# A change to a kernel

A Trainium2 kernel in raw Bass. Each change is traced through the code before it is run; then its result is given, and at the end why.

## The inputs

From the reference program:

~~~python
kernel_name = 'mk_hybrid_d1_jaxref_r4_1cff83'
~~~

The reference program's inputs, by name, type and shape:

~~~text
L0_attn_a_x: float32 [8, 1024, 256]
L0_attn_a_Wq: float32 [256, 256]
L0_attn_a_Wk: float32 [256, 256]
L0_attn_a_Wv: float32 [256, 256]
L0_attn_a_Wo: float32 [256, 256]
L0_attn_b_Wq: float32 [256, 256]
L0_attn_b_bq: float32 [256]
L0_attn_b_Wk: float32 [256, 256]
L0_attn_b_bk: float32 [256]
L0_attn_b_Wv: float32 [256, 256]
L0_attn_b_bv: float32 [256]
L0_attn_b_Wo: float32 [256, 256]
L0_attn_b_bo: float32 [256]
L0_ffn_wf: float32 [256, 256]
L0_ffn_uf: float32 [256, 256]
L0_ffn_bf: float32 [256]
L0_ffn_wi: float32 [256, 256]
L0_ffn_ui: float32 [256, 256]
L0_ffn_bi: float32 [256]
L0_ffn_wc: float32 [256, 256]
L0_ffn_uc: float32 [256, 256]
L0_ffn_bc: float32 [256]
L0_ffn_wo: float32 [256, 256]
L0_ffn_uo: float32 [256, 256]
L0_ffn_bo: float32 [256]
L0_ffn_in_c: float32 [256]
~~~

## The kernel

This version passes the check below. Parts that the changes do not touch are left out, as marked.

~~~python
from contextlib import ExitStack
import concourse.bass as bass
from concourse import mybir
F32 = mybir.dt.float32
BF16 = mybir.dt.bfloat16
I32 = mybir.dt.int32
ALU = mybir.AluOpType
ACT = mybir.ActivationFunctionType
AX = mybir.AxisListType
P = 128
B, T, D = 8, 1024, 256
H = 16
HD = D // H
NT = T // P
KT = D // P
CH = 512
HV = HD + 1
SLOT = 64
# ... lines 19 to 36 left out
HEADS = 4
GROUP = HEADS * NU
GROUPS = H // HEADS
# ... lines 40 to 46 left out
C_BQ, C_BK, C_BF, C_BI, C_BC, C_IN = (2 * n for n in range(6))
SPLIT = ((0, 0), (0, 1), (1, 0))
class Counts:
# ... lines 50 to 54 left out
    def at(self, end):
        return end[1]
    def next(self, name, n=1):
        return self.at(self.later(name, n))
# ... lines 59 to 69 left out
for phase in (1, 2):
    for stage in range(-2, B + 1):
        if 0 <= stage + 1 < B:
            TURNS.append((phase, "ln1", stage + 1))
        if 1 <= stage:
            TURNS += [(phase, "o", stage - 1), (phase, "ln2", stage - 1)]
NORMS = []
for phase in (1, 2):
    for stage in range(-2, B + 1):
        if 1 <= stage:
            NORMS.append((phase, "ln2", stage - 1))
# ... lines 81 to 86 stand in the diff
    n = NORMS.index((phase, which, b))
    return KT * (TURNS.index(NORMS[n - 1]) + 1) if n else 0
def mixer_kernel(nc, x, weights, cols, rows, key_rows, masks, out):
    with ExitStack() as ctx:
        def sb(name, shape, dt):
            return ctx.enter_context(nc.sbuf_tensor(name, shape, dt))
        def ps(name, shape, dt):
# ... lines 94 to 100 stand in the diff
            "sp_log", "phi_done", "q_split", "own_full", "own_taken", "kt_full", "kt_in", "sum_full", "sum_taken",
            "pv_done", "heads_ready", "heads_turned",
            "pk_low", "pk_sent0", "pk_sent1", "pk_sent2", "pk_sent3", "pk_in0", "pk_in1", "pk_in2",
# ... lines 104 to 110 left out
        for phase in (1, 2):
# ... lines 112 to 116 left out
        x1_dram = nc.dram_tensor("x_after_attention", (B, T, D), F32, kind="Internal").ap()
        x2_dram = nc.dram_tensor("x_after_ffn", (B, T, D), F32, kind="Internal").ap()
        xw_dram = nc.dram_tensor("x_times_wo", (B, T, D), F32, kind="Internal").ap()
        W = [sb(f"w_{part}", [P, 12, KT, D], BF16) for part in ("high", "low")]
        XA = sb("x_for_attention", [P, NT, D], F32)
        XR = sb("x_residual", [P, NT, D], F32)
        XN = sb("ln", [P, NT, D], F32)
        XL = sb("ln_low", [P, NT, D], BF16)
        ON = sb("attention_out", [P, NT, D], F32)
        OL = sb("attention_out_low", [P, NT, D], BF16)
        XI = sb("ffn_h", [P, 2, 2 * D], F32)
        XW = sb("x_wo_out", [P, 2, 2 * D], F32)
        XT1 = [sb(f"ln1_turned_{part}", [P, KT, T], BF16) for part in ("high", "low")]
        XT2 = [sb(f"ln2_turned_{part}", [P, KT, T], BF16) for part in ("high", "low")]
        VB = sb("values", [P, NT, H * HV], F32)
        QK = sb("qk_block", [P, 2, T], F32)
        QKP = [sb(f"qk_{part}", [P, 2, T], BF16) for part in ("high", "low")]
# ... lines 134 to 141 left out
        CS = sb("state_doubled", [P, KT, T], F32)
        CP = [sb(f"state_{part}", [P, KT, T], BF16) for part in ("high", "low")]
        TG = sb("gate_tanhs", [P, 3, CH], F32)
        CU = sb("state_part_of_h", [P, NT, D], F32)
        ST = sb("ln_stats", [P, NT, 6], F32)
        MV = sb("ln_mean_var", [P, 2, NT, 2], F32)
        VE = sb("ln_var_eps", [P, NT], F32)
        NY = sb("ln_newton", [P, NT], F32)
        RS = sb("ln_rstd", [P, 2, NT], F32)
        COL = sb("feature_vectors", [P, 12], F32)
        ROW = sb("row_vectors", [P, 3, D], F32)
# ... lines 153 to 157 left out
        own = sb("mask_own_head", [P, GH * HV], BF16)
        even_odd = sb("mask_even_odd", [P, 2], F32)
# ... lines 160 to 165 stand in the diff
        KSF = KS[:, :, :].rearrange("p a b -> p (a b)").bitcast(F32)
        PRF = PR[:, :, :].rearrange("p a b -> p (a b)")
        CUF = CU[:, :, :].rearrange("p a b -> p (a b)")
        QH = [[[by_head_block(PRF[:, n * KT * T:(n + 1) * KT * T])[:, e, :] for e in range(KT)] for n in range(2)],
              [[QKP[e][:, :, :].rearrange("p a b -> p (a b)").bitcast(F32) for e in range(KT)],
               [by_head_block(CUF)[:, e, :] for e in range(KT)]]]
        KF = [by_head_block(QSF[:, 0:KT * T]), by_head_block(KSF[:, 0:KT * T])]
# ... lines 173 to 178 stand in the diff
            columns = columns.bitcast(F32) if t.dtype == BF16 else columns
            return [columns[:, n * KT * CH:(n + 1) * KT * CH] for n in range(columns.shape[1] // (KT * CH))]
        qs_halves, ks_halves, pr_halves = halves_of(QS), halves_of(KS), halves_of(PR)
        FX = [halves_of(XA), halves_of(VB), [halves_of(t)[0] for t in QKP], pr_halves[0:2], pr_halves[4:6],
              ks_halves[0:2], halves_of(ON), halves_of(XR)]
        FW = [halves_of(QK), [halves_of(t)[0] for t in (XI, OL)], [halves_of(t)[0] for t in XT1], pr_halves[2:4], qs_halves[0:2],
              [MIX[:, n * KT * CH:(n + 1) * KT * CH] for n in range(2)], [qs_halves[2], ks_halves[2]], halves_of(XN)]
        G = [ps(f"general_{n}", [P, CH], F32) for n in range(2)]
        SB = [ps(f"scores_{n}", [P, CH], F32) for n in range(2)]
        TB = [ps(f"turned_scores_{n}", [P, CH], F32) for n in range(2)]
        OB = [ps(f"out_of_heads_{n}", [P, CH], F32) for n in range(2)]
# ... lines 190 to 193 left out
        general_of = {"act": [], "dve": []}
        def tokens(t, b):
# ... lines 196 to 203 stand in the diff
            return [t[:, r % 2, :] for t in QKP]
        def batch_in(b):
            return 0 <= b < B
# ... lines 207 to 212 left out
        def upper_of(t, k):
            return flat(t[:, :, :]).bitcast(BF16).rearrange("p (n d) -> p n d", n=NT)[:, :, 2 * P * k + 1:2 * P * (k + 1):2]
        STAGES = range(-2 * BATCH, (B + 1) * BATCH)
        block = ctx.enter_context(nc.Block())
# ... lines 217 to 230 stand in the diff
                for part, at in rows_of:
                    sp.dma_start(dst[:, at:at + HD, :], part_of[part]).then_inc(done, 16)
            def store_xw(b):
                for c in range(4):
                    sp.wait_ge(sem["xw_out"], w.next("xw_out"))
# ... lines 236 to 238 left out
            def load_x(fb):
                if fb:
                    sp.wait_ge(sem["ln_norm1"], 4 * norms_to(1, "ln1", fb - 1))
                sp.dma_start(XA[:, :, :], tokens(x, fb)).then_inc(sem["xa_full1"], 16)
            def load_residual(phase, b):
# ... lines 244 to 250 left out
                    sp.wait_ge(sem["x2_out"], 16 * (b + 1))
                sp.dma_start(XR[:, :, :], tokens(x if phase == 1 else x2_dram, b)).then_inc(sem[f"x2_in{phase}"], 16)
# ... lines 253 to 273 stand in the diff
                else:
                    sp.wait_ge(sem["x2_out"], 16 * fb)
                    sp.wait_ge(sem["ln_norm2"], 4 * norms_to(2, "ln1", fb - 1))
                sp.wait_ge(sem["x3_out1"], 16 * (fb + 1))
                sp.dma_start(XA[:, :, :], tokens(x1_dram, fb)).then_inc(sem["xa_full2"], 16)
# ... lines 279 to 289 left out
            def load_group(gg):
# ... lines 291 to 296 left out
                at, h0 = 2 * (gg % 3), HEADS * (gg % GROUPS)
                for g in range(2):
                    for stack, dram, n in ((QS, q_dram, QROWS), (KS, k_dram, KROWS)):
                        sp.dma_start(stack[SLOT * g:SLOT * g + n, at:at + 2, :],
                                     dram[bb % 2, h0 + g:h0 + HEADS:2, 0:n, :].rearrange("h r t -> r h t")
                                     ).then_inc(sem[f"pk_in{gg % 3}"], 16)
# ... lines 303 to 314 stand in the diff
            def free_for_final(b):
                if b == 0:
                    sp.wait_ge(sem["x2_out"], 16 * B)
                    sp.wait_ge(sem["ln_norm2"], 4 * norms_to(2, "ln1", B - 1))
                    sp.wait_ge(sem["pk_low"], 4 * B)
                elif b == 1:
# ... lines 321 to 323 left out
                    sp.wait_ge(sem["xt_dve"], KT * (TURNS.index((2, "o", B - 1)) + 1))
# ... lines 325 to 334 left out
                elif b == 6:
                    sp.wait_ge(sem["o_low2"], 2 * B)
                    sp.wait_ge(sem["xt_dve"], KT * (TURNS.index((2, "o", B - 1)) + 1))
                elif b == 7:
                    sp.wait_ge(sem["x3_out2"], 16 * B)
                    sp.wait_ge(sem["ln_norm2"], 4 * norms_to(2, "ln2", B - 1))
                    sp.wait_ge(sem["xt_dve"], KT * len(TURNS))
            def by_rows(t, b, half):
                return t[b].rearrange("(p n) d -> p (n d)", p=P)[:, half * KT * CH:(half + 1) * KT * CH]
            def load_final(b):
                free_for_final(b)
                sp.wait_ge(sem["x3_out2"], 16 * (b + 1))
                for n in range(2):
                    sp.wait_ge(sem[f"xw_stored{n}"], 16 + 2 * 16 * (B + b + 1))
# ... lines 349 to 355 stand in the diff
                if batch_in(b + 2):
                    if b + 2:
# ... lines 358 to 381 left out
                if batch_in(b + 2):
                    sp.wait_ge(sem["h_added"], 4 * (b + 3))
                    sp.dma_start(tokens(x2_dram, b + 2), XA[:, :, :]).then_inc(sem["x2_out"], 16)
# ... lines 385 to 398 left out
        def _(pe):
# ... lines 400 to 402 left out
            def drain_general():
                for end in general.rest():
                    pe.wait_ge(sem[end[0]], w.at(end))
            def general_bank(consumer):
                end = general.turn(w.later(consumer))
                if end:
                    pe.wait_ge(sem[end[0]], w.at(end))
                place[0] += 1
                return G[(place[0] - 1) % 2]
            def turn_part(high, low, part, k, bank):
                for n in range(NT):
                    at = slice(k * P, (k + 1) * P)
                    src = low[:, n, at] if part else top(high[:, n, at])
                    mm = pe.transpose(bank[:, :].bitcast(BF16)[:, n * P:(n + 1) * P], src, ident[:, :])
                mm.then_inc(sem[("g_act", "g_dve")[k]], 1)
            def by_feature(bank, m, src, e, c, first=0, last=6):
                todo = [(k, wp, xp) for k in range(KT) for wp, xp in SPLIT]
                for n in range(first, last):
                    k, wp, xp = todo[n]
                    mm = pe.matmul(bank[:, :], W[wp][:, m, k, e * P:(e + 1) * P], src[xp][:, k, c * CH:(c + 1) * CH],
                                   start=(n == 0), stop=(n == 5))
                return mm
            def by_token(bank, m, src, c, tiles=(0, 1), apart=False):
                for n in tiles:
                    t0 = (2 * c + n) * P
                    at = slice(2 * c + n, T, NT) if apart else slice(t0, t0 + P)
                    todo = [(k, xp, wp) for k in range(KT) for xp, wp in SPLIT]
                    for i, (k, xp, wp) in enumerate(todo):
                        mm = pe.matmul(bank[:, n * D:(n + 1) * D], src[xp][:, k, at], W[wp][:, m, k, :],
                                       start=(i == 0), stop=(i == len(todo) - 1))
                return mm
            def gate_piece(unit, bank, first, last):
# ... lines 435 to 437 left out
                todo = [(m, k, wp, xp, src) for m, src in ((wm, XT2), (um, CP)) for k in range(KT) for wp, xp in SPLIT]
                if unit == 0 and first == 0:
                    pe.wait_ge(sem["state_split"], w.next("state_split"))
                for n in range(first, last):
                    m, k, wp, xp, src = todo[n]
                    mm = pe.matmul(bank[:, :], W[wp][:, m, k, e * P:(e + 1) * P], src[xp][:, k, c * CH:(c + 1) * CH],
# ... lines 444 to 446 left out
            def state_part(apart):
                pe.wait_ge(sem["state_split"], w.next("state_split"))
                for c in range(4):
# ... lines 450 to 456 stand in the diff
                return bank
            def own_scores(n):
                b, c = n // NT, n % NT
                if c == 0:
                    pe.wait_ge(sem["phi_done"], 4 * (b + 1))
                    pe.wait_ge(sem["q_split"], KT * (b + 1))
# ... lines 463 to 466 left out
                at = slice(c * P, (c + 1) * P)
                for e in range(KT):
                    for odd in range(2):
                        for i in range(4):
                            rows_ = slice(32 * i, 32 * (i + 1))
                            mm = pe.matmul(STB[i][:, (2 * e + odd) * P:(2 * e + odd + 1) * P], KF[b % 2][rows_, e, at],
                                           QH[b % 2][odd][e][rows_, at], start=True, stop=True)
                mm.then_inc(sem["own_full"], 1)
            def keys_turned(n):
# ... lines 476 to 480 left out
                for e in range(KT):
                    mm = pe.transpose(SB[0][:, e * P:(e + 1) * P], KF[b % 2][:, e, c * P:(c + 1) * P], ident32[:, :])
                mm.then_inc(sem["kt_full"], 1)
            def sum_chunk(n):
# ... lines 485 to 491 left out
                for e in range(KT):
# ... lines 493 to 538 left out
            def masked(bank, pieces, mask, at_end):
                blocks = [first + tiles - 1 if at_end else first
                          for i, k0, tiles, first in pieces if (k0 + tiles == i + 1 if at_end else i == k0)]
                if len(blocks) == 2:
                    step = blocks[1] - blocks[0]
# ... lines 544 to 551 left out
            def attend(s):
                m = s + LEAD
                mx = mask_max = ex = mask_ex = None
                if 0 <= m < STEPS:
                    gg, u, g = m // GROUP, m % GROUP // HEADS, (m % HEADS) ^ 1
                    r, at = 2 * (gg % 3) + g // 2, SLOT * (g % 2)
# ... lines 558 to 560 left out
                    if end:
                        pe.wait_ge(sem[end[0]], w.at(end))
# ... lines 563 to 570 left out
                if 0 <= s < STEPS:
                    gg, ue, g = s // GROUP, s % GROUP // HEADS, s % HEADS
                    r, at = 2 * (gg % 3) + g // 2, SLOT * (g % 2)
# ... lines 574 to 579 left out
                    for n, (j, i0, tiles, first) in enumerate(EXP_UNITS[ue]):
                        ex = pe.matmul(bank_t[:, first * P:(first + tiles) * P],
                                       KS[at:at + KROWS, r, j * P:(j + 1) * P],
                                       QS[at:at + KROWS, r, i0 * P:(i0 + tiles) * P],
# ... lines 584 to 592 left out
            def values_unit(unit):
# ... lines 594 to 600 left out
                for j, i0, tiles, first in EXP_UNITS[u]:
                    half = i0 // 4
                    at = (i0 - 4 * half) * P
                    for g in range(HEADS):
                        h = HEADS * (gg % GROUPS) + g
                        mm = pe.matmul(OB[half][32 * g:32 * g + HV, at:at + tiles * P],
                                       values[:, j, HV * h:HV * (h + 1)],
                                       PR[:, (HEADS * unit + g) % SLOTS, first * P:(first + tiles) * P],
# ... lines 609 to 611 left out
            def turn_max(gg):
                pe.wait_ge(sem["mx_parts"], gg + 1)
                end = scores.turn(w.later("mx_row"))
                if end:
                    pe.wait_ge(sem[end[0]], w.at(end))
# ... lines 617 to 626 left out
            def fill(phase, b, k):
                nb, pb = b + 1, b - 1
                if batch_in(nb):
                    if 1 <= k <= 4:
                        part, n = (k - 1) // 2, (k - 1) % 2
                        if k == 1:
                            pe.wait_ge(sem[f"ln_low{phase}"], 4 * norms_to(phase, "ln1", nb))
                        turn_part(XN, XL, part, n, general_for(("act", "dve")[n], ("xt_act", "xt_dve")[n]))
                    for e, k0 in ((0, 5), (1, 29)):
                        if k0 <= k < k0 + 8:
# ... lines 637 to 642 stand in the diff
                                            3 * piece, 3 * piece + 3)
                            if piece:
                                mm.then_inc(sem["g_act"], 1)
                    for c0, k0 in ((0, 25), (2, 37)):
                        if k0 <= k < k0 + 4:
# ... lines 648 to 653 stand in the diff
                if batch_in(pb):
                    if 13 <= k <= 16:
                        part, n = (k - 13) // 2, (k - 13) % 2
                        if k == 13:
                            pe.wait_ge(sem[f"o_low{phase}"], 2 * (pb + 1))
                        turn_part(ON, OL, part, n, general_for(("act", "dve")[n], ("xt_act", "xt_dve")[n]))
# ... lines 660 to 668 left out
                    if 54 <= k <= 57:
                        part, n = (k - 54) // 2, (k - 54) % 2
                        if k == 54:
                            pe.wait_ge(sem[f"ln_low{phase}"], 4 * norms_to(phase, "ln2", pb))
                        turn_part(XN, XL, part, n, general_for(("act", "dve")[n], ("xt_act", "xt_dve")[n]))
                    if 59 <= k <= 66:
# ... lines 675 to 680 stand in the diff
                        if n:
                            mm.then_inc(sem["g_act"], 1)
# ... lines 683 to 687 left out
            for s in STAGES:
                linear_attention(s)
# ... lines 690 to 696 stand in the diff
                attend(s)
                if kk % HEADS == HEADS - 1 and 0 < s // HEADS <= STEPS // HEADS:
# ... lines 699 to 709 left out
        def _(act):
            w = Counts()
            def step(instruction):
                instruction.then_inc(sem["act_step"], 1)
                act.wait_ge(sem["act_step"], w.next("act_step"))
            def gate_tanh(unit, bank):
                group, g = unit // 3, unit % 3
                if group and g == 0:
                    act.wait_ge(sem["gate_used"], w.next("gate_used"))
                act.wait_ge(sem["g_act"], w.next("g_act"))
                at = (C_BF, C_BI, C_BC)[g] + group % 2
                nc.scalar.activation(TG[:, g, :], bank, ACT.Tanh,
                                     bias=COL[:, at:at + 1], scale=1.0 if g == 2 else 0.5
                                     ).then_inc(sem["gate"], 1)
            def state_high():
                act.wait_ge(sem["gate_used"], w.next("gate_used"))
                nc.scalar.copy(flat(CP[0][:, :, :]), flat(CS[:, :, :])).then_inc(sem["state_high"], 1)
            for c in range(2):
                act.sem_inc(sem[f"xw_stored{c}"], 16)
            act.wait_ge(sem["const_ready"], w.next("const_ready"))
            act.wait_ge(sem["const_stored"], w.next("const_stored", 96))
            def general_in():
                act.wait_ge(sem["g_act"], w.next("g_act"))
                return general_of["act"].pop(0)[:, :]
            def keys_in(n):
# ... lines 735 to 738 left out
                nc.scalar.copy(KB[:, m % 2, :], SB[0][:, 0:D]).then_inc(sem["kt_in"], 1)
            def chunk_heads(n):
                act.wait_ge(sem["pv_done"], n + 1)
                if n:
                    act.wait_ge(sem["o_taken1"], n)
# ... lines 744 to 749 stand in the diff
                    else:
                        act.wait_ge(sem["q_split"], 2 * nb + r // 2)
                nc.scalar.copy(QK[:, r % 2, c * CH:(c + 1) * CH], general_in()).then_inc(sem["pk_raw1"], 1)
            def softplus(nb, r, n):
                if n == 0:
# ... lines 755 to 757 left out
                    step(nc.scalar.activation(U, QK[:, r % 2, :], ACT.Abs))
                elif n == 1:
                    step(nc.scalar.activation(U, U, ACT.Exp, scale=-1.0))
                else:
                    nc.scalar.activation(U, U, ACT.Ln, bias=1.0).then_inc(sem["sp_log"], 1)
            def turned_in(dst, part):
                nc.scalar.copy(dst[part][:, 0, :], general_in().bitcast(BF16)).then_inc(sem["xt_act"], 1)
# ... lines 765 to 781 left out
            def send_max(gg):
                act.wait_ge(sem["mx_row"], gg + 1)
                r = 2 * (gg % 3)
                for g in range(2):
                    for n in range(2):
                        at = 2 * NT * (2 * g + n)
                        act.dma_start(QS[SLOT * g + QROWS + n:SLOT * g + QROWS + n + 1, r:r + 2, :].rearrange(
                            "a r (b c) -> a (r b) c", c=P), MR[at:at + 2 * NT, gg % 2, :]
                            ).then_inc(sem[f"mx_sent{gg % 2}"], 16)
            def qk_in(nb, r, c):
# ... lines 792 to 795 left out
                at = slice(c * CH, (c + 1) * CH)
                src = general_in()
                bias = (C_BK if r % 2 else C_BQ) + r // 2
                nc.scalar.activation(QK[:, r % 2, at], src, ACT.Identity, bias=COL[:, bias:bias + 1])
                nc.scalar.activation(QKP[0][:, r % 2, at], src, ACT.Identity,
                                     bias=COL[:, bias:bias + 1]).then_inc(sem["pk_raw2"], 1)
            def fill(phase, b, k):
                nb, pb, fb = b + 1, b - 1, b + 2
# ... lines 804 to 819 left out
                if batch_in(pb):
# ... lines 821 to 824 left out
                    if k in (61, 63, 65, 67):
                        c = (k - 61) // 2
                        act.wait_ge(sem[f"xw_stored{c % 2}"], w.next(f"xw_stored{c % 2}", 16))
# ... lines 828 to 858 left out
        def _(dve):
            w = Counts()
            place = [0]
            def step(instruction):
                instruction.then_inc(sem["dve_step"], 1)
                dve.wait_ge(sem["dve_step"], w.next("dve_step"))
            def taken_bank():
                dve.wait_ge(sem["g_dve"], w.next("g_dve"))
                place[0] += 1
                return G[(place[0] - 1) % 2][:, :]
            def gates(group):
                e, c = group % 2, group // 2
                dve.wait_ge(sem["gate"], w.next("gate", 3))
                cs = CS[:, e, c * CH:(c + 1) * CH]
                dve.scalar_tensor_tensor(out=TG[:, 0, :], in0=TG[:, 0, :], scalar=1.0, in1=cs,
                                         op0=ALU.add, op1=ALU.mult)
                step(dve.scalar_tensor_tensor(out=TG[:, 1, :], in0=TG[:, 1, :], scalar=1.0, in1=TG[:, 2, :],
                                              op0=ALU.add, op1=ALU.mult))
                dve.scalar_tensor_tensor(out=cs, in0=TG[:, 0, :], scalar=0.5, in1=TG[:, 1, :],
                                         op0=ALU.mult, op1=ALU.add).then_inc(sem["gate_used"], 1)
            def newton(which, n):
                rs = RS[:, which, :]
                if n == 0:
                    for t in range(NT):
                        i = dve.bn_aggr(MV[:, which, t, :], ST[:, t, :])
                    step(i)
                elif n == 1:
                    step(dve.tensor_scalar(VE[:, :], MV[:, which, :, 1], LN_EPS, None, ALU.add))
                elif n == 2:
                    step(dve.tensor_scalar(rs.bitcast(I32), VE[:, :].bitcast(I32), 1, None, ALU.logical_shift_right))
                elif n == 3:
                    step(dve.tensor_scalar(rs.bitcast(I32), rs.bitcast(I32), -1.0, float(0x5F3759DF),
                                           ALU.mult, ALU.add))
                elif n % 3 == 1:
                    step(dve.tensor_tensor(NY[:, :], rs, rs, ALU.mult))
                elif n % 3 == 2:
                    step(dve.scalar_tensor_tensor(out=NY[:, :], in0=NY[:, :], scalar=-0.5, in1=VE[:, :],
                                                  op0=ALU.mult, op1=ALU.mult))
                else:
                    i = dve.scalar_tensor_tensor(out=rs, in0=NY[:, :], scalar=1.5, in1=rs, op0=ALU.add, op1=ALU.mult)
                    step(i)
            NEWTON = 13
            def state_part():
                for c in range(4):
                    bank = taken_bank()
                    for n in range(2):
                        i = dve.tensor_tensor(CU[:, 2 * c + n, :], bank[:, n * D:(n + 1) * D],
                                              ROW[:, 2, :], ALU.add)
                    i.then_inc(sem["cu"], 1)
                dve.wait_ge(sem["cu"], w.next("cu", 4))
            dve.wait_ge(sem["const_in"], w.next("const_in", 64))
# ... lines 910 to 915 left out
            stage = flat(XN[:, 0:3, :])
            for n, t in enumerate((ident, mask_t, mask_s, keep)):
                dve.tensor_copy(t[:, :], stage[:, n * P:(n + 1) * P])
            dve.tensor_copy(ident32[:, :], stage[:, 0:P])
            dve.tensor_copy(own[:, :], stage[:, 4 * P:4 * P + SW])
            for n in range(2):
                dve.tensor_reduce(even_odd[:, n:n + 1], stage[:, 4 * P:4 * P + SW].rearrange(
                    "p (h a v) -> p a h v", a=2, v=HV)[:, n, :, 0], AX.X, ALU.add)
            dve.tensor_scalar(COL[:, C_BQ:C_BQ + 2], COL[:, C_BQ:C_BQ + 2], HD ** -0.5, None, ALU.mult)
            dve.tensor_scalar(COL[:, C_BF:C_BF + 4], COL[:, C_BF:C_BF + 4], 0.5, None, ALU.mult)
# ... lines 926 to 941 stand in the diff
                    step(dve.tensor_copy(high, stage))
                    dve.tensor_tensor(low, stage, high, ALU.subtract).then_inc(sem["w_split"], 1)
            def set_state():
                step(dve.memset(CS[:, :, :], 0.0))
                for k in range(KT):
                    i = dve.tensor_scalar(CS[:, k, :], CS[:, k, :], COL[:, C_IN + k:C_IN + k + 1], None, ALU.add)
                step(i)
# ... lines 949 to 957 stand in the diff
            def turned_in(dst, part):
                dve.tensor_copy(dst[part][:, 1, :], general_in().bitcast(BF16)).then_inc(sem["xt_dve"], 1)
            def own_mask(n, i):
# ... lines 961 to 964 left out
                dve.tensor_tensor(PT[:, i, :].rearrange("p (a b) -> p a b", a=4),
                                  STB[i][:, :].rearrange("p (a b) -> p a b", a=4),
                                  keep[:, :].rearrange("p (a b) -> p a b", a=1).broadcast_to([P, 4, P]),
                                  ALU.mult).then_inc(sem["own_taken"], 1)
            def sum_in(n):
# ... lines 970 to 973 left out
                dve.tensor_tensor(SF[:, m % 2], XB[:, 0:KT * SW].rearrange("p (k v) -> p k v", k=KT),
                                  own[:, :].rearrange("p (k v) -> p k v", k=1).broadcast_to([P, KT, SW]),
                                  ALU.mult).then_inc(sem["sum_taken"], 1)
            def take_chunk(n):
                dve.wait_ge(sem["heads_turned"], n + 1)
                src = SB[1][:, :].rearrange("p (h v) -> p h v", v=32)
                rec = REC[:, 0:2, :].rearrange("p a n -> p (a n)")
                step(dve.tensor_scalar(rec, src[:, :, HD], DEN_EPS, None, ALU.add))
                step(dve.reciprocal(rec, rec))
                dve.tensor_tensor(ON[:, n % NT, :].rearrange("p (h v) -> p h v", v=HD), src[:, :, 0:HD],
                                  rec.rearrange("p (h a) -> p h a", a=1).broadcast_to([P, H, HD]), ALU.mult
                                  ).then_inc(sem["o_taken1"], 1)
            def phi(nb, r):
                n = 4 * nb + r
                dve.wait_ge(sem["sp_log"], n + 1)
                if r % 2 and nb >= 2:
                    dve.wait_ge(sem["pv_done"], NT * (nb - 1))
# ... lines 991 to 999 stand in the diff
                if c == 0 and nb >= 2:
                    dve.wait_ge(sem["pv_done"], NT * (nb - 1))
# ... lines 1002 to 1004 left out
            def max_unit(m):
# ... lines 1006 to 1009 left out
                for i, k0, tiles, first in MAX_UNITS[u]:
                    at = i + (NT if k0 else 0)
                    r = dve.tensor_reduce(MP[:, gg % 2, g, at:at + 1], max_bank[m][:, first * P:(first + tiles) * P],
# ... lines 1013 to 1019 left out
            def take_heads(gg, half):
                dve.wait_ge(sem["ot_turned"], 2 * gg + half + 1)
                src = OB[half][:, :].rearrange("p (i g v) -> p i g v", i=4, v=32)
                rec = REC[:, 0:2, :].rearrange("p a (i g) -> p (a i) g", g=HEADS)
                step(dve.reciprocal(rec, src[:, :, :, HD]))
                at = HEADS * HD * (gg % GROUPS)
                dve.tensor_tensor(ON[:, 4 * half:4 * half + 4, at:at + HEADS * HD].rearrange(
                    "p i (g v) -> p i g v", v=HD), src[:, :, :, 0:HD],
                    rec.rearrange("p i (g a) -> p i g a", a=1).broadcast_to([P, 4, HEADS, HD]), ALU.mult
                    ).then_inc(sem["o_taken2"], 1)
            def values_in(nb, c):
                if c == 0 and nb >= 2:
                    dve.wait_ge(sem["probs_used"], NU * GROUPS * (nb - 1))
                dst = V[nb % 2][:, 2 * c:2 * c + 2, :].rearrange("p n (h v) -> p n h v", v=HV)
                bank = general_in()
                for n in range(2):
                    i = dve.tensor_tensor(dst[:, n, :, 0:HD], bank[:, n * D:(n + 1) * D].rearrange(
                        "p (h v) -> p h v", v=HD), ROW[:, 0, :].rearrange("p (h v) -> p h v", v=HD), ALU.add)
                i.then_inc(sem["v_ready2"], 1)
            def fill(phase, b, k):
                nb, pb, fb = b + 1, b - 1, b + 2
# ... lines 1041 to 1047 left out
                if batch_in(pb):
                    if k in (15, 17):
                        turned_in(XT2, (k - 15) // 2)
                    if k in (19, 21, 23, 25):
                        c = (k - 19) // 2
                        bank = general_in()
                        if c == 0 and phase == 1:
                            dve.wait_ge(sem["x2_in1"], 16 * (pb + 1))
                        if c == 0 and phase == 2:
                            dve.wait_ge(sem["x2_biased"], pb + 1)
                        dve.tensor_tensor(pair(XR, c), bank, pair(XR, c), ALU.add).then_inc(sem[f"x3_done{phase}"], 1)
                    if 26 <= k < 34:
                        if k == 26:
                            dve.wait_ge(sem[f"x3_done{phase}"], 4 * (pb + 1))
                        i = dve.bn_stats(ST[:, k - 26, :], XR[:, k - 26, :])
                        if k == 33:
                            step(i)
                    if 34 <= k < 41:
                        for n in range(2 * (k - 34), min(2 * (k - 34) + 2, NEWTON)):
                            newton(1, n)
                        if k == 40 and phase == 2:
                            dve.sem_inc(sem["stat2_2"], 1)
# ... lines 1070 to 1094 stand in the diff
                if j in (1, 3, 5, 7) and chunk_in(n):
                    own_mask(n, j // 2)
                if j == 8 and chunk_in(n) and n % NT < LAST:
                    sum_in(n)
                if j == 16 and chunk_in(n):
# ... lines 1100 to 1106 stand in the diff
                b, k = s // BATCH, s % BATCH
                gg, kk = s // GROUP, s % GROUP
                if 0 <= s + LEAD < STEPS:
# ... lines 1110 to 1119 left out
            for n in range(2 * B + behind):
                if n < 2 * B:
# ... lines 1122 to 1124 left out
                    dve.tensor_tensor(a, a, flat(CU[:, 4 * (n % 2):4 * (n % 2) + 4, :]), ALU.add
# ... lines 1126 to 1132 left out
        def _(pool):
            w = Counts()
            def state_low():
                pool.wait_ge(sem["state_high"], w.next("state_high"))
                pool.tensor_tensor(flat(CP[1][:, :, :]), flat(CS[:, :, :]), flat(CP[0][:, :, :]), ALU.subtract
                                   ).then_inc(sem["state_split"], 1)
            pool.wait_ge(sem["const_ready"], w.next("const_ready"))
            pool.wait_ge(sem["const_stored"], w.next("const_stored", 96))
# ... lines 1141 to 1145 left out
            def add_h(fb, c):
# ... lines 1147 to 1149 left out
                pool.tensor_tensor(pair(XA, c), pair(XA, c), XI[:, c % 2, :], ALU.add).then_inc(sem["h_added"], 1)
            def out_low(bb, k):
                pool.wait_ge(sem["o_taken2"], 2 * (GROUPS * bb + 2 * k + 2))
                pool.tensor_tensor(OL[:, :, k * P:(k + 1) * P], ON[:, :, k * P:(k + 1) * P], upper_of(ON, k),
                                   ALU.subtract).then_inc(sem["o_low2"], 1)
            def chunks_low(bb, half):
                pool.wait_ge(sem["o_taken1"], NT * bb + NT // 2 * (half + 1))
                src = flat(ON[:, NT // 2 * half:NT // 2 * (half + 1), :])
                pool.tensor_tensor(flat(OL[:, NT // 2 * half:NT // 2 * (half + 1), :]), src, top(src), ALU.subtract
                                   ).then_inc(sem["o_low1"], 1)
            def split_q(nb, e):
# ... lines 1161 to 1163 left out
                for odd in range(2):
                    i = pool.tensor_scalar(QH[nb % 2][odd][e], QK[:, 0, :], even_odd[:, odd:odd + 1], None, ALU.mult)
                i.then_inc(sem["q_split"], 1)
            def qk_low(nb, r):
                pool.wait_ge(sem["pk_raw2"], 2 * (4 * nb + r + 1))
                high, low = parts_of(r)
                pool.tensor_tensor(low, QK[:, r % 2, :], high, ALU.subtract).then_inc(sem["pk_low"], 1)
            def split_max(gg):
# ... lines 1172 to 1179 left out
                pool.wait_ge(sem["pool_step"], w.next("pool_step"))
# ... lines 1181 to 1183 left out
            def normalise(phase, which, src, c):
                for t in (2 * c, 2 * c + 1):
                    i = pool.tensor_scalar(XN[:, t, :], src[:, t, :], MV[:, which, t, 0:1], RS[:, which, t:t + 1],
                                           ALU.subtract, ALU.mult)
# ... lines 1188 to 1199 stand in the diff
                    elif c:
                        ln_low(phase, done, c - 1)
                ln_low(phase, done, 3)
            def ln_low(phase, done, c):
                pool.wait_ge(sem[f"ln_norm{phase}"], done + c + 1)
                pool.tensor_tensor(pair(XL, c), pair(XN, c), top(pair(XN, c)), ALU.subtract
                                   ).then_inc(sem[f"ln_low{phase}"], 1)
            for b in range(-2, B + 1):
# ... lines 1208 to 1220 stand in the diff
                if batch_in(pb):
                    state_low()
            for b in range(-2, B + 1):
                nb, pb, fb = b + 1, b - 1, b + 2
# ... lines 1225 to 1227 left out
                if batch_in(pb):
                    out_low(pb, 1)
# ... lines 1230 to 1247 left out
                if batch_in(pb):
                    layer_norm(2, 2, XR, pb)
                if group_in(GROUPS * b + 2):
                    split_max(GROUPS * b + 2)
                if batch_in(fb):
                    layer_norm(2, 1, XA, fb)
# ... lines 1254 to 1257 left out
                if batch_in(b):
                    pool.wait_ge(sem["x2_in2"], 16 * (b + 1))
                    for c in range(4):
                        i = pool.tensor_tensor(XR[:, 2 * c:2 * c + 2, :], XR[:, 2 * c:2 * c + 2, :],
                                               ROW[:, 1:2, :].broadcast_to([P, 2, D]), ALU.add)
# ... lines 1263 to 1265 left out
                if batch_in(pb):
# ... lines 1267 to 1312 left out
~~~

## The check

Each version is built for the chip and then run in the instruction-level simulator with its race detector on. The run must end, and the outputs must be finite and agree with the reference within bounds. A version can fail by a data race, a semaphore race, a deadlock, NaN or inf, wrong values, a read of memory that it has not written, or a refusal by the build. The simulator fills memory that was never written with NaN and refuses most reads of bytes that still belong to an earlier tile.

## Change 1, to the kernel above

~~~diff
--- before.py
+++ after.py
@@ -81,6 +81,8 @@
         if stage + 2 < B:
             NORMS.append((phase, "ln1", stage + 2))
 PARTS = 2 * KT
+def by_vector(phase, which, b):
+    return phase == 1 and (which == 2 or b < 2)
 def norms_to(phase, which, b):
     return sum(1 for n in NORMS[:NORMS.index((phase, which, b)) + 1] if n[0] == phase)
 def turned_before(phase, which, b):
@@ -94,7 +96,7 @@
             return ctx.enter_context(nc.psum_tensor(name, shape, dt))
         sem = {}
         for name in (
-            "const_in", "const_ready", "const_stored", "w_in0", "w_in1", "w_split",
+            "const_in", "const_ready", "const_stored", "w_in0", "w_in1", "w_in2", "w_in3", "w_split",
             "g_act", "g_dve", "xt_act", "xt_dve", "xw_out", "xw_stored0", "xw_stored1",
             "gate", "gate_used", "state_high", "state_split", "cu", "act_step", "dve_step", "pool_step",
             "hx_in0", "hx_in1", "h_sum", "h_tanh", "h_added", "x2_out", "x2_biased",
@@ -160,6 +162,8 @@
         SW = GH * HV
         V = [VB[:, :, :], MIX[:, 0:NT * H * HV].rearrange("p (n v) -> p n v", n=NT)]
         OT = MIX[:, NT * H * HV:NT * H * HV + CH]
+        def flat(t):
+            return t.rearrange("p a b -> p (a b)")
         def by_head_block(columns):
             return columns.rearrange("p (k t) -> p k t", k=KT)
         QSF = QS[:, :, :].rearrange("p a b -> p (a b)").bitcast(F32)
@@ -173,6 +177,7 @@
         KB = QSF[:, KT * T:KT * T + 2 * D].rearrange("p (a d) -> p a d", a=2)
         SF = KSF[:, KT * T:KT * T + 2 * KT * SW].rearrange("p (a k v) -> p a k v", a=2, k=KT)
         PT = PR[:, 8:12, :]
+        WS = [flat(ON[:, 4 * n:4 * n + 4, :]) for n in range(2)]
         U = XI[:, :, :].rearrange("p a b -> p (a b)")
         def halves_of(t):
             columns = t[:, :, :].rearrange("p a b -> p (a b)")
@@ -196,8 +201,6 @@
             return t[b].rearrange("(n p) d -> p n d", p=P)
         def pair(t, c):
             return t[:, 2 * c:2 * c + 2, :].rearrange("p n d -> p (n d)")
-        def flat(t):
-            return t.rearrange("p a b -> p (a b)")
         def top(columns):
             return columns.bitcast(BF16)[:, 1::2]
         def parts_of(r):
@@ -217,14 +220,11 @@
         @block.sync
         def _(sp):
             w = Counts()
-            def load_weights(first, rounds, waits_from):
-                for r in range(rounds):
-                    if r >= waits_from:
-                        sp.wait_ge(sem["w_split"], w.next("w_split"))
-                    for m in range(2):
-                        src = weights[first + 2 * r + m].rearrange("(k p) e -> p k e", p=P)
-                        dst = QK[:, r % 2, m * KT * D:(m + 1) * KT * D].rearrange("p (k e) -> p k e", k=KT)
-                        sp.dma_start(dst, src).then_inc(sem[f"w_in{r % 2}"], 16)
+            def load_weights(first, r, stage, done):
+                for m in range(2):
+                    src = weights[first + 2 * r + m].rearrange("(k p) e -> p k e", p=P)
+                    dst = stage[:, m * KT * D:(m + 1) * KT * D].rearrange("p (k e) -> p k e", k=KT)
+                    sp.dma_start(dst, src).then_inc(sem[f"w_in{done}"], 16)
             def store_block(par, r, part_of, done):
                 dst = (k_dram if r % 2 else q_dram)[par, 8 * (r // 2):8 * (r // 2) + 8]
                 rows_of = ((0, 0), (0, HD), (1, 2 * HD)) if r % 2 else ((0, 0), (1, HD), (0, 2 * HD))
@@ -253,21 +253,21 @@
             def store_residual(phase, pb):
                 sp.wait_ge(sem[f"x3_done{phase}"], 4 * (pb + 1))
                 sp.dma_start(tokens(x1_dram, pb), XR[:, :, :]).then_inc(sem[f"x3_out{phase}"], 16)
+            load_x(0)
             sp.dma_start(COL[:, :], cols).then_inc(sem["const_in"], 16)
             sp.dma_start(ROW[:, :, :], rows.partition_broadcast(P)).then_inc(sem["const_in"], 16)
             sp.dma_start(flat(XN[:, 0:3, :])[:, 0:4 * P + SW], masks).then_inc(sem["const_in"], 16)
             sp.dma_start(CUF[0:3 * H, 0:T], key_rows).then_inc(sem["const_in"], 16)
-            load_weights(0, 2, 2)
-            load_x(0)
-            load_weights(8, 4, 0)
-            sp.wait_ge(sem["w_split"], w.next("w_split", 2))
-            sp.wait_ge(sem["const_ready"], w.next("const_ready"))
+            for r in range(2):
+                load_weights(0, r, QK[:, r, :], r)
+            for r in range(2):
+                load_weights(8, r, WS[r], 2 + r)
+            sp.wait_ge(sem["const_ready"], 1)
             for par in range(2):
                 sp.dma_start(k_dram[par, :, ROWS:ROWS + 3, :], QKP[0][0:3 * H, 0, :]).then_inc(sem["const_stored"], 16)
                 sp.dma_start(q_dram[par, :, ROWS:ROWS + 3, :], QKP[1][0:3 * H, 0, :]).then_inc(sem["const_stored"], 16)
                 sp.dma_start(k_dram[par, :, ROWS + 3:ROWS + 5, :], QKP[1][0:2 * H, 1, :]
                              ).then_inc(sem["const_stored"], 16)
-            sp.wait_ge(sem["const_stored"], w.next("const_stored", 96))
             def load_x1(fb):
                 if fb == 0:
                     sp.wait_ge(sem["ln_norm1"], 4 * norms_to(1, "ln1", B - 1))
@@ -303,12 +303,17 @@
             for b in range(-2, B + 1):
                 if batch_in(b + 2) and b + 2:
                     load_x(b + 2)
+                if b == -1:
+                    for r in (2, 3):
+                        sp.wait_ge(sem["w_split"], r + 1)
+                        load_weights(8, r, WS[r % 2], 2 + r % 2)
                 if batch_in(b - 1):
                     store_residual(1, b - 1)
                 if batch_in(b):
                     load_residual(1, b)
                 if b == B:
-                    load_weights(4, 2, 2)
+                    for r in range(2):
+                        load_weights(4, r, QK[:, r, :], r)
                     load_x1(0)
                 if batch_in(b - 1):
                     store_xw(b - 1)
@@ -349,7 +354,7 @@
                 for half in range(2):
                     sp.dma_start(FW[b][half], by_rows(xw_dram, b, half)).then_inc(sem[f"fin_in{b}"], 16)
                     sp.dma_start(FX[b][half], by_rows(x1_dram, b, half)).then_inc(sem[f"fin_in{b}"], 16)
-            sp.wait_ge(sem["w_split"], w.next("w_split", 2))
+            sp.wait_ge(sem["w_split"], 8)
             for b in range(-2, B + 1):
                 if batch_in(b):
                     load_group(GROUPS * b + 2)
@@ -450,7 +455,6 @@
                     by_token(general_bank("cu"), UO, CP, c, apart=apart).then_inc(sem["g_dve"], 1)
                 drain_general()
             pe.wait_ge(sem["const_ready"], w.next("const_ready"))
-            pe.wait_ge(sem["w_split"], w.next("w_split", 6))
             def general_for(engine, consumer):
                 bank = general_bank(consumer)
                 general_of[engine].append(bank)
@@ -637,6 +641,8 @@
                             unit, piece = (k - k0) // 2, (k - k0) % 2
                             if k == 5:
                                 drain_general()
+                                if nb == 0 and phase == 1:
+                                    pe.wait_ge(sem["w_split"], 1)
                             if piece == 0:
                                 held["bank"] = general_for("act", f"pk_raw{phase}")
                             mm = by_feature(held["bank"], (Q_, K_)[unit // 2], XT1, e, unit % 2,
@@ -648,6 +654,8 @@
                             c, n = c0 + (k - k0) // 2, (k - k0) % 2
                             if n == 0:
                                 held["bank"] = general_for("dve", f"v_ready{phase}")
+                                if nb == 0 and c == 0:
+                                    pe.wait_ge(sem["w_split"], 2)
                             mm = by_token(held["bank"], V_, XT1, c, (n,))
                             if n:
                                 mm.then_inc(sem["g_dve"], 1)
@@ -675,6 +683,8 @@
                         c, n = (k - 59) // 2, (k - 59) % 2
                         if k == 59:
                             drain_general()
+                            if pb == 0:
+                                pe.wait_ge(sem["w_split"], 6)
                         if n == 0:
                             held["bank"] = general_for("act", "xw_out")
                         mm = by_token(held["bank"], WO, XT2, c, (n,))
@@ -690,7 +700,7 @@
                 fill(1, s // BATCH, s % BATCH)
             drain_general()
             state_part(False)
-            pe.wait_ge(sem["w_split"], w.next("w_split", 2))
+            pe.wait_ge(sem["w_split"], 8)
             for s in STAGES:
                 b, k = s // BATCH, s % BATCH
                 gg, kk = s // GROUP, s % GROUP
@@ -744,6 +754,8 @@
                 nc.scalar.copy(OT, OB[0][:, :]).then_inc(sem["heads_ready"], 1)
             def raw_in(nb, r, c):
                 n = 4 * nb + r
+                if c == 0 and n < 2:
+                    act.wait_ge(sem["w_split"], n + 1)
                 if c == 0 and n >= 2:
                     if r % 2:
                         act.wait_ge(sem["phi_done"], n - 1)
@@ -926,16 +938,16 @@
             dve.tensor_scalar(COL[:, C_IN:C_IN + 2], COL[:, C_IN:C_IN + 2], 2.0, None, ALU.mult
                               ).then_inc(sem["const_ready"], 1)
             dve.wait_ge(sem["const_ready"], w.next("const_ready"))
-            def split_weights(first, rounds, slot):
-                for r in range(rounds):
-                    dve.wait_ge(sem[f"w_in{r % 2}"], w.next(f"w_in{r % 2}", 32))
+            def split_weights(first, slot, stages, done):
+                for r, stage in enumerate(stages):
+                    at = f"w_in{done + r % 2}"
+                    dve.wait_ge(sem[at], w.next(at, 32))
                     for m in range(2):
                         s = slot + 2 * r + m
-                        stage = QK[:, r % 2, m * KT * D:(m + 1) * KT * D]
+                        part = stage[:, m * KT * D:(m + 1) * KT * D]
                         scale = 0.5 if s in HALF else HD ** -0.5 if first == 4 and s == Q_ else None
                         if scale is not None:
-                            step(dve.tensor_scalar(stage, stage, scale, None, ALU.mult))
-                    stage = QK[:, r % 2, :]
+                            step(dve.tensor_scalar(part, part, scale, None, ALU.mult))
                     s = slot + 2 * r
                     high = W[0][:, s:s + 2].rearrange("p m k e -> p (m k e)")
                     low = W[1][:, s:s + 2].rearrange("p m k e -> p (m k e)")
@@ -949,9 +961,6 @@
                 step(dve.tensor_copy(CP[0][:, :, :], CS[:, :, :]))
                 dve.tensor_tensor(CP[1][:, :, :], CS[:, :, :], CP[0][:, :, :], ALU.subtract
                                   ).then_inc(sem["state_split"], 1)
-            split_weights(0, 2, 0)
-            split_weights(8, 4, 4)
-            set_state()
             def general_in():
                 dve.wait_ge(sem["g_dve"], w.next("g_dve"))
                 return general_of["dve"].pop(0)[:, :]
@@ -991,9 +1000,9 @@
                 t = QK[:, r % 2, :]
                 step(dve.tensor_scalar(t, t, 0.0, PHI_EPS, ALU.max, ALU.add))
                 dve.tensor_tensor(KF[nb % 2][:, r // 2, :] if r % 2 else t, t, U, ALU.add).then_inc(sem["phi_done"], 1)
-            def normalise(c):
+            def normalise(which, src, c):
                 for t in (2 * c, 2 * c + 1):
-                    i = dve.tensor_scalar(XN[:, t, :], XR[:, t, :], MV[:, 1, t, 0:1], RS[:, 1, t:t + 1],
+                    i = dve.tensor_scalar(XN[:, t, :], src[:, t, :], MV[:, which, t, 0:1], RS[:, which, t:t + 1],
                                           ALU.subtract, ALU.mult)
                 i.then_inc(sem["ln_norm1"], 1)
             def plain_values_in(nb, c):
@@ -1070,25 +1079,36 @@
                     if phase == 1 and 43 <= k < 47:
                         if k == 43:
                             dve.wait_ge(sem["xt_dve"], turned_before(1, "ln2", pb))
-                        normalise(k - 43)
+                        normalise(1, XR, k - 43)
                     if k in (56, 58):
                         turned_in(XT2, (k - 56) // 2)
                     if k in (87, 105, 123, 141):
                         gates((k - 87) // 18)
                 if batch_in(fb):
-                    if 62 <= k < 70:
-                        if k == 62 and phase == 1:
+                    at = k + 56 if phase == 1 and fb == 1 else k
+                    if 62 <= at < 70:
+                        if at == 62 and phase == 1:
                             dve.wait_ge(sem["xa_full1"], 16 * (fb + 1))
-                        if k == 62 and phase == 2:
+                        if at == 62 and phase == 2:
                             dve.wait_ge(sem["h_added"], 4 * (fb + 1))
-                        i = dve.bn_stats(ST[:, k - 62, :], XA[:, k - 62, :])
-                        if k == 69:
+                        i = dve.bn_stats(ST[:, at - 62, :], XA[:, at - 62, :])
+                        if at == 69:
                             step(i)
-                    if 70 <= k < 77:
-                        for n in range(2 * (k - 70), min(2 * (k - 70) + 2, NEWTON)):
+                    if 70 <= at < 77:
+                        for n in range(2 * (at - 70), min(2 * (at - 70) + 2, NEWTON)):
                             newton(0, n)
-                        if k == 76:
+                        if at == 76:
                             dve.sem_inc(sem[f"stat1_{phase}"], 1)
+                    if phase == 1 and by_vector(1, 1, fb) and at == 77:
+                        if turned_before(1, "ln1", fb):
+                            dve.wait_ge(sem["xt_dve"], turned_before(1, "ln1", fb))
+                        for c in range(4):
+                            normalise(0, XA, c)
+                if phase == 1 and b == -2 and k == 80:
+                    split_weights(0, 0, [QK[:, r, :] for r in range(2)], 0)
+                if phase == 1 and b == -1 and k == 80:
+                    split_weights(8, 4, [WS[r % 2] for r in range(4)], 2)
+                    set_state()
             for s in STAGES:
                 b, k = s // BATCH, s % BATCH
                 n, j = s // CHUNK, s % CHUNK
@@ -1100,7 +1120,7 @@
                     take_chunk(n)
                 fill(1, b, k)
                 if b == B and k == 50:
-                    split_weights(4, 2, 0)
+                    split_weights(4, 0, [QK[:, r, :] for r in range(2)], 0)
             state_part()
             set_state()
             for s in STAGES:
@@ -1188,12 +1208,12 @@
                 i.then_inc(sem[f"ln_norm{phase}"], 1)
             def layer_norm(phase, which, src, b):
                 done = 4 * (norms_to(phase, f"ln{which}", b) - 1)
-                if (phase, which) != (1, 2):
+                if not by_vector(phase, which, b):
                     pool.wait_ge(sem[f"stat{which}_{phase}"], b + 1)
                     if turned_before(phase, f"ln{which}", b):
                         pool.wait_ge(sem["xt_dve"], turned_before(phase, f"ln{which}", b))
                 for c in range(4):
-                    if (phase, which) != (1, 2):
+                    if not by_vector(phase, which, b):
                         normalise(phase, which - 1, src, c)
                         if c:
                             ln_low(phase, done, c - 1)
@@ -1208,13 +1228,15 @@
                 nb, pb, fb = b + 1, b - 1, b + 2
                 if batch_in(pb):
                     chunks_low(pb, 1)
+                if fb == 1:
+                    layer_norm(1, 1, XA, fb)
                 if batch_in(nb):
                     split_q(nb, 0)
                 if batch_in(pb):
                     layer_norm(1, 2, XR, pb)
                 if batch_in(nb):
                     split_q(nb, 1)
-                if batch_in(fb):
+                if batch_in(fb) and fb != 1:
                     layer_norm(1, 1, XA, fb)
                 if batch_in(b):
                     chunks_low(b, 0)
~~~

### Trace

1. Hunks in order.
 - `by_vector(phase, which, b)`: true in phase 1 for ln2, and for ln1 of batches 0 and 1.
 - Semaphores `w_in2` and `w_in3` are added.
 - `flat` moves up. `WS[n]` is a view of `ON[:, 4n:4n+4, :]`.
 - `load_weights` handles one round with a named stage and no wait.
 - Sync prologue: `load_x(0)` goes first, rounds 0 and 1 of weights 8.. go to `WS`, and sync's own `const_stored` wait goes.
 - Sync loop: rounds 2 and 3 load at `b == -1`; weights 4.. go to QK at `b == B`.
 - Literal waits on `w_split` replace counted ones. The PE prologue wait for 6 becomes waits at k=5, at V's first tile and at k=59. ACT's `raw_in` gains one.
 - `split_weights` takes a stage list. It runs at b=-2 and b=-1 (k=80), with `set_state` after the second.
 - DVE `normalise` takes `which, src`. Batch 1's ln1 statistics shift 56 steps earlier.
 - Pool: the first two ln1 norms are only `ln_low`, and batch 1's moves ahead of `split_q`.

2. Shapes. `ON[:, 4n:4n+4, :]` is 4×256 = 1024 fp32 columns. A round writes m=0 to 0..511 and m=1 to 512..1023 (KT*D = 512). The stage fits and the two views are disjoint. QK[:, r, :] is T = 1024 columns. No new tensor is allocated.

3. `w_split` count, all increments from DVE. `split_weights(0, ...)` gives 1 and 2, `split_weights(8, ...)` gives 3 to 6, and `split_weights(4, ...)` gives 7 and 8. Each increment sits on the `low` subtract, after `step(dve.tensor_copy(high, stage))` has been waited for, so a count covers both halves of W. The final waits for 8 on PE and sync agree.

4. Are `WS` slots overwritten too early? Sync waits `sem["w_split"], r + 1`: 3 for r=2, when WS[0]'s first round has been split, and 4 for r=3, likewise for WS[1]. DVE's waits on `w_in2` are 32 then 64, and the second 32 is issued only after DVE passed the first and raised 3. `w_in0` likewise goes 32, then 64 at b=B. The Trainium skill says that only the full 16 of each DMA proves landing; here two DMAs make 32 and both must be complete, and since the next pair on the same semaphore is issued only after DVE has passed that wait, no other DMA can fill the count.

5. Does that handshake hang? DVE at b=-1, k=80 needs sync at b=-1. Sync first does `load_x(1)`, waiting `ln_norm1 >= 4`, which DVE raised at b=-2, k=77. Sync then reaches w_split 3, which DVE raises from round 0, loaded in the prologue. Sync at b=-2 prints no action that applies, since load_x(0) is excluded there. The chain closes.

6. Who else uses ON before the stage is free? `take_chunk` writes ON from chunk 0, which is at s ≥ 0 (b=0), after DVE has itself finished b=-1, k=80. DVE had waited for all loads into WS. `chunks_low` waits `o_taken1`. No other printed access is earlier.

7. QK. ACT's first write at nb=0, r=0 waits 1; r=1 waits 2. These are exactly the splits that read QK[:, 0] and QK[:, 1]. At b=B, sync loads QK after `store_residual(1, B - 1)`, which waits x3_done1 = 32. DVE then splits at k=50, past the k=25 residual additions, so slots 0 to 3 are no longer being read for the last batch.

8. PE weight readiness. Q and K at k=5 wait 1, which covers slots 0 and 1. V waits 2, covering slots 2 and 3. The slot constants are in left-out lines; the printed order Q/K, then V, fits. The projection taken by DVE at k=19..25 for pb=0 comes after the wait for 2. At k=59 the wait is 6, covering slots 4..11, before WO. Gates need the turned ln2 (k=54..57), so they follow; they also wait `state_split`, raised by `set_state` only after split 6.

9. Batch 0 ln1 on DVE. k=62..69 follow `xa_full1 >= 16`, and the newton steps end in `step`. k=77 normalises XA into XN. Earlier XN content is the mask stage, read only by DVE ops before `const_ready`, which DVE awaited. Pool's `layer_norm` skips its own normalise and waits `ln_norm1` at 1, 2, 3, 4 before each `ln_low`. PE waits `ln_low1 >= 4`. Producer and consumer agree.

10. Batch 1 ln1. With at = k+56, statistics fall on k=6..13 at b=-1, newton on k=14..20 and normalise on k=21. DVE waits `xt_dve` for batch 0's turn; PE turns it at k=1..4, and pool's lows of XN precede those turns. XN and XL are therefore free. ST, VE and NY are shared with ln2's statistics, but pb = -2 there, so nothing interleaves. `stat1_1` is still raised for each fb, so pool's `b + 1` for batch 2 is 3 as counted.

11. Can pool's new order hang? At b=-1 pool waits `ln_norm1` up to 8 before `split_q(0, 0)`. ACT's `raw_in(0, 2, ·)` waits `q_split`, so DVE must reach k=21 without needing r=2. PE starts e=1 at k=29, and r=0 and r=1 use k=5..12 with weights already split. DVE's k=6 wait on `xa_full1 >= 32` needs only `load_x(1)`. DVE reaches k=21 first, so the cycle does not form. Leaving batch 1's statistics at k=62 would have made pool's new order wait on itself; the shift is consistent.

12. XA and MV reuse. `load_x(2)` waits ln_norm1 >= 8, after DVE's reads. Pool reads MV and RS from batch 2 on; DVE rewrites them only after the next `xa_full1`, which follows pool's ln_norm1. `ln_norm1` is raised by DVE for norms 1 and 2, then by pool, which first waits `xt_dve`. A wait for 4 or 8 cannot be met by a later norm's increments.

13. Removed `const_stored` wait on sync. ACT and pool still wait 96. Pool's `split_q` (odd batches) and `qk_low` and ACT's `qk_in` rewrite the QKP views, all behind that wait. Sync's later reads of the extra DRAM rows follow phase-1 work by ACT and pool that sync awaits, such as x3_done through the whole chain. The order holds transitively.

14. `set_state` moved to b=-1. CS and CP are first used by gates at b=1 and by pool's `state_low`, which sits behind `state_high` and `gate_used`. `state_split` is 1 before PE's first wait. COL is not rewritten after the prologue.

15. The riskiest new access is the DMA of rounds 2 and 3 into `WS` inside ON; `sp.wait_ge(sem["w_split"], r + 1)` and DVE's wait for 64 on `w_in2`/`w_in3` close it. The next is pool's reorder, closed by k=21 preceding k=29. No printed line leads to a failure, so a pass is the forecast; what remains is left-out code, such as the exact slot constants.

Verdict before the run: it passes the check (chance of passing: 86 in 100).

### Result

The version passed the check. It also gave the right result on a Trainium2 chip.

## Why change 1 passed

A near version failed with a semaphore race:

~~~text
SemaphoreRace: DVE (I-26828) waits for semaphore $103 w_in0 >= 32, which can be met by SP (I-57) (incremented it to 16), SP (I-58) (incremented it to 32) and also by SP (I-61) (incremented it to 48), SP (I-62) (incremented it to 64): on hardware the wait may pass after either.
~~~

From that version to this one (the hunks that bear on the fault; 2 others are left out):

~~~diff
--- before.py
+++ after.py
@@ -97,5 +97,5 @@
         sem = {}
         for name in (
-            "const_in", "const_ready", "const_stored", "w_in0", "w_in1", "w_split",
+            "const_in", "const_ready", "const_stored", "w_in0", "w_in1", "w_in2", "w_in3", "w_split",
             "g_act", "g_dve", "xt_act", "xt_dve", "xw_out", "xw_stored0", "xw_stored1",
             "gate", "gate_used", "state_high", "state_split", "cu", "act_step", "dve_step", "pool_step",
@@ -221,9 +221,9 @@
         def _(sp):
             w = Counts()
-            def load_weights(first, r, stage):
+            def load_weights(first, r, stage, done):
                 for m in range(2):
                     src = weights[first + 2 * r + m].rearrange("(k p) e -> p k e", p=P)
                     dst = stage[:, m * KT * D:(m + 1) * KT * D].rearrange("p (k e) -> p k e", k=KT)
-                    sp.dma_start(dst, src).then_inc(sem[f"w_in{r % 2}"], 16)
+                    sp.dma_start(dst, src).then_inc(sem[f"w_in{done}"], 16)
             def store_block(par, r, part_of, done):
                 dst = (k_dram if r % 2 else q_dram)[par, 8 * (r // 2):8 * (r // 2) + 8]
@@ -260,7 +260,7 @@
             sp.dma_start(CUF[0:3 * H, 0:T], key_rows).then_inc(sem["const_in"], 16)
             for r in range(2):
-                load_weights(0, r, QK[:, r, :])
+                load_weights(0, r, QK[:, r, :], r)
             for r in range(2):
-                load_weights(8, r, WS[r])
+                load_weights(8, r, WS[r], 2 + r)
             sp.wait_ge(sem["const_ready"], 1)
             for par in range(2):
@@ -307,5 +307,5 @@
                     for r in (2, 3):
                         sp.wait_ge(sem["w_split"], r + 1)
-                        load_weights(8, r, WS[r % 2])
+                        load_weights(8, r, WS[r % 2], 2 + r % 2)
                 if batch_in(b - 1):
                     store_residual(1, b - 1)
@@ -939,7 +939,8 @@
                               ).then_inc(sem["const_ready"], 1)
             dve.wait_ge(sem["const_ready"], w.next("const_ready"))
-            def split_weights(first, slot, stages):
+            def split_weights(first, slot, stages, done):
                 for r, stage in enumerate(stages):
-                    dve.wait_ge(sem[f"w_in{r % 2}"], w.next(f"w_in{r % 2}", 32))
+                    at = f"w_in{done + r % 2}"
+                    dve.wait_ge(sem[at], w.next(at, 32))
                     for m in range(2):
                         s = slot + 2 * r + m
@@ -1105,7 +1106,7 @@
                             normalise(0, XA, c)
                 if phase == 1 and b == -2 and k == 80:
-                    split_weights(0, 0, [QK[:, r, :] for r in range(2)])
+                    split_weights(0, 0, [QK[:, r, :] for r in range(2)], 0)
                 if phase == 1 and b == -1 and k == 80:
-                    split_weights(8, 4, [WS[r % 2] for r in range(4)])
+                    split_weights(8, 4, [WS[r % 2] for r in range(4)], 2)
                     set_state()
             for s in STAGES:
~~~

The place most easily broken is the prologue, where sync issues four weight rounds with no wait between them: two into `QK`, then two into `WS`.

In the near version both kinds used `w_in{r % 2}`. Its message shows DVE I-26828 waiting for `w_in0 >= 32`, with SP I-57 and I-58 (to 16 and 32) and also I-61 and I-62 (to 48 and 64) able to meet it. By the order in which sync raises `w_in0`, these are round 0's two DMAs into `QK[:, 0, :]` and the two into `WS[0]`. Increments from the `WS[0]` loads could let DVE split `QK[:, 0, :]` before its data had landed.

Here `load_weights(8, r, WS[r], 2 + r)` raises `w_in2` and `w_in3`, and `at = f"w_in{done + r % 2}"` makes DVE wait on the same ones. `w_in0` has only two DMAs of 16 before its first wait. The second pair on `w_in2` or `w_in3` is held by `sp.wait_ge(sem["w_split"], r + 1)` until DVE has passed the first.

The rule comes from the message and from the Trainium skill's DMA page: DMAs in flight that share a semaphore can fill each other's count, so each in-flight slot that is waited for on its own needs its own.

The trace in hindsight. Step 4 came nearest: 32 then 64 on `w_in2` for the `WS` loads, and `w_in0` going to 64 only at b=B. It did not spell out the four unwaited prologue rounds that make the new names necessary, and step 15 ranked the refill of `WS` first.

Step 12 is false in "then by pool": pool raises the third norm (ln1, batch 2), but the fourth is ln2 of batch 0, and `by_vector` gives every phase-1 ln2 to DVE.

Steps 6, 8, 11 and 13 rested partly on left-out lines: chunk placement, slot constants, DVE's batch-0 fill and other waits. The pass settles in the simulator the doubts about hangs and values there; the chip run gave the right result as well.

To carry over. When a change issues loads into a second staging buffer before the first buffer's loads have been waited for, check that no wait for one buffer's loads alone is on a completion semaphore shared between the two, unless the other's increments are ordered after that wait or after the increments it counts, since otherwise either pair can fill the other's count.
